# A change to a kernel

A Trainium2 kernel in raw Bass. Each change is traced through the code before it is run; then its result is given, and at the end why.

## The inputs

From the reference program:

~~~python
kernel_name = 'mk_prb_d2_jaxref_r4_fd5a7d'
~~~

The reference program's inputs, by name, type and shape:

~~~text
L0_attn_x: float32 [8, 512, 256]
L0_attn_W_DQ: float32 [128, 16]
L0_attn_W_UQ: float32 [16, 128]
L0_attn_W_DKV: float32 [256, 16]
L0_attn_W_UKV: float32 [32, 256]
L0_attn_W_QR: float32 [64, 16]
L0_attn_W_KR: float32 [64, 16]
L0_attn_W_O: float32 [16, 16]
L0_attn_q_norm_w: float32 [16]
L0_attn_k_norm_w: float32 [16]
L0_ffn_router_weight: float32 [8, 256]
L0_ffn_router_bias: float32 [8]
L0_ffn_gate_up_proj: float32 [8, 1024, 256]
L0_ffn_gate_up_proj_bias: float32 [8, 1024]
L0_ffn_down_proj: float32 [8, 256, 512]
L0_ffn_down_proj_bias: float32 [8, 256]
L1_attn_Wq: float32 [256, 256]
L1_attn_Wk: float32 [256, 256]
L1_attn_Wv: float32 [256, 256]
L1_attn_Wo: float32 [256, 256]
L1_ffn_ln1_w: float32 [256]
L1_ffn_ln2_w: float32 [256]
L1_ffn_Wq: float32 [256, 256]
L1_ffn_Wk: float32 [256, 64]
L1_ffn_Wv: float32 [256, 64]
L1_ffn_Wo: float32 [256, 256]
L1_ffn_Wr: float32 [256, 8]
L1_ffn_Wg: float32 [8, 256, 512]
L1_ffn_Wu: float32 [8, 256, 512]
L1_ffn_Wd: float32 [8, 512, 256]
~~~

## The kernel

This version passes the check below. Parts that the changes do not touch are left out, as marked.

~~~python
from contextlib import ExitStack
import numpy as np
import concourse.bass as bass
from concourse import mybir
P = 128
F32 = mybir.dt.float32
F32R = mybir.dt.float32r
BF16 = mybir.dt.bfloat16
I32 = mybir.dt.int32
ALU = mybir.AluOpType
ACT = mybir.ActivationFunctionType
AX = mybir.AxisListType
RMAX = bass.bass_isa.ReduceOp.max
B, T, D = 8, 512, 256
H, HD = 16, 16
HKV = 4
E, F = 8, 512
NT = T // P
DC = D // P
FC = F // P
NP = H // 2
NTOK = B * T
NCH = NTOK // 512
SW = 64
SHIFT = 3 * HD
MASKED = -1.0e30
LN_EPS, QK_EPS, RMS_EPS = 1e-5, 1.1920929e-07, 1e-5
ALPHA, LIMIT = 1.702, 7.0
NEWTON = 21
Q_UNITS = []
K_UNITS = []
# ... lines 32 to 34 left out
NU = len(Q_UNITS)
PT_AT = {0: 0, 1: 512, 3: 896, 2: 1024}
PT_W = 1280
class Chain:
    def __init__(self, eng, sem):
        self.eng, self.sem, self.n = eng, sem, 0
    def __call__(self, ins):
        self.n += 1
        ins.then_inc(self.sem, 1)
        self.eng.wait_ge(self.sem, self.n)
class Ring:
    def __init__(self, banks):
        self.banks, self.uses, self.at = banks, [], {}
    def add(self, name, engine):
        self.at[name] = len(self.uses)
        self.uses.append(engine)
    def bank(self, name):
        return self.banks[self.at[name] % len(self.banks)]
    def full(self, name):
        return self.at[name] + 1
    def before(self, name):
        n = self.at[name] - len(self.banks)
        if n < 0:
            return None
        return self.uses[n], self.uses[:n + 1].count(self.uses[n])
def bcast(ap, axis, n):
    shape = list(ap.shape)
    shape.insert(axis, n)
    return ap.unsqueeze(axis).broadcast_to(shape)
def program(nc, dram, outs):
    ctx = ExitStack()
    with ctx:
        build(nc, dram, outs, ctx)
def build(nc, dram, outs, ctx):
    def sb(name, shape, dt=F32, stack=ctx):
        if stack is not ctx:
            name = f"{name}_{nc.next_id()}"
        return stack.enter_context(nc.sbuf_tensor(name, shape, dt))
# ... lines 73 to 75 left out
    x1_dram = nc.dram_tensor("x1_scratch", [NTOK, D], F32).ap()
    z_dram = nc.dram_tensor("z_scratch", [NTOK, D], F32).ap()
    x1_rows = x1_dram.rearrange("(b t p) d -> b p t d", p=P, t=NT)
    z_rows = z_dram.rearrange("(b t p) d -> b p t d", p=P, t=NT)
    banks = [ctx.enter_context(nc.psum_tensor(f"bank{i}", [P, 512], F32)) for i in range(8)]
    x_banks, gate_bank, up_bank, down_bank = banks[0:2], banks[2], banks[3], banks[4]
    ident = sb("ident", [P, P])
    ident_bf = sb("ident_bf", [P, P], BF16)
    masks_bf = sb("masks_bf", [P, 2, P], BF16)
    halves = sb("halves", [P, 2, 34])
    tie = sb("tie", [P, E, E])
    flag = sb("flag", [P, 8])
    flag_all = sb("flag_all", [P, 8])
    flag_int = sb("flag_int", [P, 1], I32)
    combine = sb("combine", [P, B * NT, E])
    acc = sb("acc", [P, B * NT, D])
    rest_h = sb("rest_h", [P, DC, NTOK], F32R)
    rest_l = sb("rest_l", [P, DC, NTOK], F32R)
    V = sb("V", [P, NT, H, HD + 1])
    xb = sb("xb", [P, NT, D])
    xT = sb("xT", [P, DC, T])
    qkr = sb("qkr", [P, NT, 3, D])
    small = sb("small", [P, 64])
    rt = sb("rt", [P, 8, NT * E])
    def sem_maker():
        made = []
        def new(name):
            s = nc.alloc_semaphore(f"{name}_{nc.next_id()}")
            made.append(s)
            return s
        def done():
            nc.clear_and_free_semaphores(made)
            nc.all_engine_barrier()
        return new, done
    def setup():
        new, done = sem_maker()
        with ExitStack() as st:
            masks = sb("masks", [P, 2, P], F32, st)
            loaded, cast, filled = new("loaded"), new("cast"), new("filled")
            with nc.Block() as block:
                @block.sync
                def _(sp):
                    sp.dma_start(ident[:, :], dram["c_ident"]).then_inc(loaded, 16)
                    sp.dma_start(masks[:, :, :], dram["c_masks"]).then_inc(loaded, 16)
                    sp.dma_start(halves[:, :, :], dram["c_halves"]).then_inc(loaded, 16)
                    sp.dma_start(tie[:, :, :], dram["c_tie"]).then_inc(loaded, 16)
                    for b in range(B):
                        sp.dma_start(acc[:, NT * b:NT * (b + 1), :], x_rows[b]).then_inc(loaded, 16)
                    sp.wait_ge(loaded, 16 * (4 + B))
                @block.vector
                def _(dve):
                    dve.memset(V[:, :, :, HD:HD + 1], 1.0).then_inc(filled, 1)
                    dve.memset(flag[:, :], 0.0).then_inc(filled, 1)
                    dve.wait_ge(loaded, 16 * (4 + B))
                    dve.tensor_copy(ident_bf[:, :], ident[:, :]).then_inc(cast, 1)
                    dve.tensor_copy(masks_bf[:, :, :], masks[:, :, :]).then_inc(cast, 1)
                    dve.wait_ge(cast, 2)
                    dve.wait_ge(filled, 2)
            done()
    def fold(weights):
        new, done = sem_maker()
        with ExitStack() as st:
            dq = sb("f_dq", [P, P], F32, st)
            uq = sb("f_uq", [P, HD], F32, st)
            dkv = sb("f_dkv", [P, 2, P], F32, st)
            ukv = sb("f_ukv", [P, 2, 2 * HD], F32, st)
            kr = sb("f_kr", [64, P], F32, st)
            qr = sb("f_qr", [64, HD], F32, st)
            wo = sb("f_wo", [HD, HD], F32, st)
            av = sb("f_av", [HD, P], F32, st)
            four = sb("f_four", [P, 4, HD], F32, st)
            bm = sb("f_bm", [P, 8], F32, st)
            loaded, products, copied, value = new("loaded"), new("products"), new("copied"), new("value")
            ps, pv = banks[0], banks[1]
            with nc.Block() as block:
                @block.sync
                def _(sp):
                    for to, name in ((dq, "dq"), (uq, "uq"), (dkv, "dkv"), (ukv, "ukv"), (kr, "kr"),
                                     (qr, "qr"), (wo, "wo"), (bm, "c_block")):
                        sp.dma_start(to[tuple(slice(None) for _ in to.shape)], dram[name]).then_inc(loaded, 16)
                @block.tensor
                def _(pe):
                    pe.wait_ge(loaded, 16 * 8)
                    pe.matmul(ps[:, 0:16], dq[:, :], uq[:, :], start=True, stop=True)
                    for c in range(2):
                        pe.matmul(ps[:, 16:32], dkv[:, c, :], ukv[:, c, 0:HD], start=(c == 0), stop=(c == 1))
                    pe.matmul(ps[:, 32:48], kr[:, :], qr[:, :], start=True, stop=True)
                    for c in range(2):
                        mm = pe.matmul(pv[0:HD, 0:P], ukv[:, c, HD:2 * HD], dkv[:, c, :],
                                       start=(c == 0), stop=(c == 1))
                    mm.then_inc(products, 1)
                    pe.wait_ge(value, 1)
                    pe.matmul(ps[:, 48:64], av[:, :], wo[:, :], start=True, stop=True).then_inc(products, 1)
                @block.vector
                def _(dve):
                    dve.wait_ge(products, 1)
                    dve.tensor_copy(av[:, :], pv[0:HD, 0:P]).then_inc(value, 1)
                    dve.wait_ge(products, 2)
                    dve.tensor_copy(four[:, :, :], ps[:, 0:64].rearrange("p (m o) -> p m o", m=4)).then_inc(copied, 1)
                    dve.wait_ge(copied, 1)
                    for m in range(4):
                        dve.tensor_tensor(weights[:, m, :].rearrange("p (h o) -> p h o", o=HD),
                                          bcast(four[:, m, :], 1, 8), bcast(bm[:, :], 2, HD),
                                          ALU.mult).then_inc(copied, 1)
                    dve.wait_ge(copied, 5)
            done()
    def rms_rows(dve, act, chain, sem_in, sem_out):
        pass
    def router(dve, chain, logits, k, exp_ready, exp_done):
        lg = rt[:, 0, :].rearrange("p (t e) -> p t e", e=E)
        return lg
    def iteration(it, kind, moe, mem, general=False):
# ... lines 188 to 192 left out
        at = bass.ds(it * NT, NT)
        at_tok = bass.ds(it * T, T)
        X = Ring(x_banks)
# ... lines 196 to 224 left out
        S = Ring(s_banks)
# ... lines 226 to 238 left out
        dve_step, act_step, pool_step = new("dve_step"), new("act_step"), new("pool_step")
        loaded, stored, x1_saved = new("loaded"), new("stored"), new("x1_saved")
        var_ready, std_ready, xn_ready = new("var_ready"), new("std_ready"), new("xn_ready")
        ms_ready, rms_ready = new("ms_ready"), new("rms_ready")
        sq_ready, xT_ready = new("sq_ready"), new("xT_ready")
        proj_ready, qk_ready = new("proj_ready"), new("qk_ready")
        qk_ms, qk_std = new("qk_ms"), new("qk_std")
# ... lines 246 to 248 left out
        cT_ready, h_ready, hms_ready, hstd_ready, hn_ready = (
            new("cT_ready"), new("h_ready"), new("hms_ready"), new("hstd_ready"), new("hn_ready"))
# ... lines 251 to 258 left out
        ctxt = qkr[:, :, 2, :]
        norm_in = xb
        block = nc.Block()
        with block as block:
            @block.sync
            def _(sp):
                if kind in ("mla", "spm"):
                    src = x_rows if kind == "mla" else x1_rows
                    sp.dma_start(xb[:, :, :], src[it]).then_inc(loaded, 16)
                if kind == "gqa":
                    sp.dma_start(x1_rows[it], acc[:, at, :]).then_inc(x1_saved, 16)
                if moe:
                    sp.wait_ge(gu_split, 4)
                    sp.dma_start(mem["raw"][:, 0:FC * D], mem["dn_dram"][it]).then_inc(dn_loaded, 16)
                    sp.wait_ge(dn_split, 2)
                    sp.dma_start(mem["raw"][:, :], mem["gu_dram"][it]).then_inc(gu_next, 16)
                if kind == "spm":
                    sp.wait_ge(x_full, X.full("Tx1"))
                    sp.dma_start(xb[:, :, :], x1_rows[it]).then_inc(loaded, 16)
                    sp.wait_ge(h_ready, 2)
                    sp.dma_start(z_rows[it], qkr[:, :, 0, :]).then_inc(stored, 16)
                    sp.wait_ge(stored, 16)
                if kind == "gqa":
                    sp.wait_ge(x1_saved, 16)
                if moe:
                    sp.wait_ge(gu_next, 16)
            @block.gpsimd
            def _(pool):
                chain = Chain(pool, pool_step)
                def low(m):
                    j = m % FC
                    pool.wait_ge(ah_ready, m + 1)
                    pool.tensor_tensor(mem["al"][:, j, :], mem["t"][m % 2][:, :], mem["ah"][:, j, :].bitcast(F32),
                                       ALU.subtract).then_inc(al_ready, 1)
                def stack(p):
                    if p == 0:
                        pool.wait_ge(qk_ready, 1)
                    if p >= 1:
                        pool.wait_ge(x_full, X.full(f"Tk{p - 1}"))
                    if p >= 2:
                        pool.wait_ge(x_full, X.full(f"Ta{p - 2}"))
                    qs, ks = mem["qst"][p % 2], mem["kst"]
                    q = qkr[:, :, 0, 2 * HD * p:2 * HD * (p + 1)].rearrange("p t (j d) -> p t j d", j=2)
                    if kind == "gqa":
                        g = p // (NP // HKV)
                        k = bcast(qkr[:, :, 1, HD * g:HD * (g + 1)], 2, 2)
                    else:
                        k = qkr[:, :, 1, 2 * HD * p:2 * HD * (p + 1)].rearrange("p t (j d) -> p t j d", j=2)
                    pool.tensor_copy(qs[:, :, :, 0:HD].bitcast(F32R), q).then_inc(pool_step, 1)
                    pool.tensor_copy(ks[:, :, :, 0:HD].bitcast(F32R), k).then_inc(pool_step, 1)
                    chain.n += 2
                    pool.wait_ge(pool_step, chain.n)
                    pool.tensor_tensor(qs[:, :, :, HD:2 * HD], q, qs[:, :, :, 0:HD], ALU.subtract).then_inc(pool_step, 1)
                    pool.tensor_tensor(ks[:, :, :, 2 * HD:3 * HD], k, ks[:, :, :, 0:HD], ALU.subtract).then_inc(pool_step, 1)
                    pool.tensor_copy(qs[:, :, :, 2 * HD:3 * HD], qs[:, :, :, 0:HD]).then_inc(pool_step, 1)
                    chain.n += 3
                    pool.wait_ge(pool_step, chain.n)
                    pool.tensor_copy(ks[:, :, :, HD:2 * HD], ks[:, :, :, 0:HD]).then_inc(stack_ready, 1)
                if attn:
                    if moe:
                        low(0)
                    stack(0)
                    if moe:
                        low(1)
                        low(2)
                    stack(1)
                    for p in range(NP):
                        c = p + 1
                        if moe:
                            low(FC * c - 1)
                        if p + 2 < NP:
                            stack(p + 2)
                        if moe and c < NCH:
                            for j in range(FC - 1):
                                low(FC * c + j)
            @block.scalar
            def _(act):
                if moe:
                    for q in range(4):
                        act.activation(mem["guh"][:, 512 * q:512 * (q + 1)], mem["raw"][:, 512 * q:512 * (q + 1)],
                                       ACT.Copy).then_inc(gu_high, 1)
                act.wait_ge(var_ready, 1)
                act.activation(small[:, 4:8], small[:, 0:4], ACT.Sqrt).then_inc(std_ready, 1)
                if kind == "gqa":
                    act.wait_ge(xn_ready, 4)
                    for t in range(NT):
                        act.activation(ctxt[:, t, :], xb[:, t, :], ACT.Square,
                                       accum_out=small[:, 16 + t:17 + t]).then_inc(sq_ready, 1)
                    act.wait_ge(ms_ready, 1)
                    act.activation(small[:, 20:24], small[:, 16:20], ACT.Sqrt).then_inc(rms_ready, 1)
                def gate(m):
                    if mem["layer"] == 0:
                        act.wait_ge(g_used, m + 1)
                        if m >= 1:
                            act.wait_ge(a_ready, m)
                        act.activation(mem["th"][:, :], mem["gc"][:, :], ACT.Tanh,
                                       scale=ALPHA / 2).then_inc(th_ready, 1)
                    else:
                        act.wait_ge(g_full, m + 1)
                        if m >= 2:
                            act.wait_ge(a_ready, m - 1)
                        act.activation((mem["gc"], mem["th"])[m % 2][:, :], gate_bank[:, :],
                                       ACT.Silu).then_inc(g_used, 1)
                def high(m):
                    act.wait_ge(a_ready, m + 1)
                    if m >= FC:
                        act.wait_ge(y_full, 2 * (m // FC))
                    act.activation(mem["ah"][:, m % FC, :], mem["t"][m % 2][:, :], ACT.Copy).then_inc(ah_ready, 1)
                def down_high():
                    act.wait_ge(dn_loaded, 16)
                    for q in range(2):
                        act.activation(mem["dnh"][:, 512 * q:512 * (q + 1)], mem["raw"][:, 512 * q:512 * (q + 1)],
                                       ACT.Copy).then_inc(dn_high, 1)
                def take(name, to, frm, scale=1.0, sem=None, release=True):
                    act.wait_ge(x_full, X.full(name))
                    return act.activation(to, frm, ACT.Copy, scale=scale)
# ... lines 375 to 390 left out
                if attn:
# ... lines 392 to 410 left out
                        else:
                            act.activation(qkr[:, t, 0, :], a[:, 0:D], ACT.Copy, scale=scale).then_inc(proj_ready, 1)
                            act.activation(qkr[:, t, 1, 0:64], a[:, D:D + 64], ACT.Copy).then_inc(proj_ready, 1)
                            act.activation(V[:, t, 0:HKV, 0:HD],
                                           a[:, D + 64:D + 128].rearrange("p (h o) -> p h o", o=HD),
                                           ACT.Copy).then_inc(x_act, 1)
                    if kind == "mla":
                        act.wait_ge(qk_ms, 1)
                        act.activation(mem["qkn"][:, :], mem["qkn"][:, :], ACT.Sqrt).then_inc(qk_std, 1)
                    if moe:
                        high(1)
                        gate(2)
                        high(2)
                        gate(3)
                    def take_q(p):
                        act.wait_ge(x_full, X.full(f"Tq{p}"))
                        act.activation(mem["qsT"][:, :], X.bank(f"Tq{p}")[:, :], ACT.Copy).then_inc(x_act, 1)
                    def probabilities(p):
                        if p >= 1:
                            act.wait_ge(x_full, X.full(f"O{p - 1}"))
                        for u in range(NU):
                            unit, bank = K_UNITS[u], S.bank(("k", p, u))
                            act.wait_ge(s_full, S.full(("k", p, u)))
                            j, first = unit[0][0], PT_AT[unit[0][1]]
                            width = sum(w for _, _, _, w in unit)
                            to, frm = mem["pt"][:, j, first:first + width], bank[:, 0:width]
                            act.activation(to, frm, ACT.Relu if kind == "spm" else ACT.Exp).then_inc(s_act, 1)
                    take_q(0)
                    for p in range(NP):
# ... lines 440 to 458 left out
                            gate(FC * c + 3)
                    if kind != "mla":
                        for c in range(DC):
                            act.wait_ge(x_full, X.full(f"Tc{c}"))
                            act.activation(xT[:, c, :], X.bank(f"Tc{c}")[:, :], ACT.Copy).then_inc(x_act, 1)
                if kind == "gqa":
                    act.wait_ge(h_ready, 4)
                    for t in range(NT):
                        act.activation(qkr[:, t, 0, :], ctxt[:, t, :], ACT.Square,
                                       accum_out=small[:, 32 + t:33 + t]).then_inc(sq_ready, 1)
                    act.wait_ge(hms_ready, 1)
                    act.activation(small[:, 36:40], small[:, 32:36], ACT.Sqrt).then_inc(hstd_ready, 1)
                    for c in range(DC):
                        act.wait_ge(x_full, X.full(f"Th{c}"))
                        act.activation(xT[:, c, :], X.bank(f"Th{c}")[:, :], ACT.Copy,
                                       scale=mem["ln"][:, 2 + c:3 + c]).then_inc(xT_ready, 1)
                        act.wait_ge(xT_ready, c + 1)
                        act.activation(rest_h[:, c, at_tok], xT[:, c, :], ACT.Copy).then_inc(rest_hi, 1)
# ... lines 477 to 483 left out
            def _(dve):
                chain = Chain(dve, dve_step)
                if moe:
                    for q in range(4):
                        dve.wait_ge(gu_high, q + 1)
                        sl = slice(512 * q, 512 * (q + 1))
                        dve.tensor_tensor(mem["gul"][:, sl], mem["raw"][:, sl], mem["guh"][:, sl].bitcast(F32),
                                          ALU.subtract).then_inc(gu_split, 1)
                    dve.tensor_copy(mem["ce"][:, :], combine[:, :, bass.ds(it, 1)]).then_inc(picked, 1)
                    if mem["layer"] == 0:
                        dve.tensor_copy(mem["be"][:, :], mem["biases"][:, bass.ds(it, 1), :]).then_inc(picked, 1)
# ... lines 495 to 499 left out
                for t in range(NT):
                    dve.bn_stats(small[:, 40 + 6 * t:46 + 6 * t] if t < 4 else None, src[t]).then_inc(dve_step, 1)
                chain.n += NT
                dve.wait_ge(dve_step, chain.n)
                for t in range(NT):
                    dve.bn_aggr(small[:, 8 + 2 * t:10 + 2 * t], small[:, 40 + 6 * t:46 + 6 * t]).then_inc(dve_step, 1)
                chain.n += NT
                dve.wait_ge(dve_step, chain.n)
                mean_var = small[:, 8:16].rearrange("p (t two) -> p t two", two=2)
                dve.tensor_scalar(small[:, 0:4], mean_var[:, :, 1], LN_EPS, None, ALU.add).then_inc(var_ready, 1)
                dve.wait_ge(std_ready, 1)
                chain(dve.reciprocal(small[:, 4:8], small[:, 4:8]))
                for t in range(NT):
                    dve.tensor_scalar(xb[:, t, :], src[t], small[:, 8 + 2 * t:9 + 2 * t], small[:, 4 + t:5 + t],
                                      ALU.subtract, ALU.mult).then_inc(xn_ready, 1)
                if kind == "gqa":
                    dve.wait_ge(sq_ready, NT)
                    dve.tensor_scalar(small[:, 16:20], small[:, 16:20], 1.0 / D, RMS_EPS, ALU.mult,
                                      ALU.add).then_inc(ms_ready, 1)
                    dve.wait_ge(rms_ready, 1)
                    dve.wait_ge(xn_ready, NT)
                    chain(dve.reciprocal(small[:, 24:28], small[:, 20:24]))
                    for t in range(NT):
                        dve.tensor_scalar(ctxt[:, t, :], xb[:, t, :], small[:, 24 + t:25 + t], None,
                                          ALU.mult).then_inc(xn_ready, 1)
                def hidden(m):
                    j = m % FC
                    t = mem["t"][m % 2]
                    if m == 0 and mem["layer"] == 0:
                        dve.wait_ge(picked, 2)
                    if mem["layer"] == 0:
                        dve.wait_ge(g_full, m + 1)
                        if m >= 1:
                            dve.wait_ge(a_ready, m)
                        dve.tensor_scalar(mem["gc"][:, :], gate_bank[:, :], mem["be"][:, j:j + 1], LIMIT,
                                          ALU.add, ALU.min).then_inc(g_used, 1)
                    dve.wait_ge(u_full, m + 1)
                    if m >= 2:
                        dve.wait_ge(al_ready, m - 1)
                    if mem["layer"] == 0:
                        dve.tensor_scalar(t[:, :], up_bank[:, :], mem["be"][:, FC + j:FC + j + 1], LIMIT + 1.0,
                                          ALU.add, ALU.min).then_inc(u_used, 1)
                        dve.wait_ge(th_ready, m + 1)
                        chain(dve.scalar_tensor_tensor(mem["gc"][:, :], mem["th"][:, :], 1.0, mem["gc"][:, :],
                                                       ALU.add, ALU.mult))
                        dve.wait_ge(u_used, m + 1)
                        dve.scalar_tensor_tensor(t[:, :], t[:, :], 1.0 - LIMIT, mem["gc"][:, :],
                                                 ALU.max, ALU.mult).then_inc(a_ready, 1)
                    else:
                        dve.wait_ge(g_used, m + 1)
                        dve.tensor_tensor(t[:, :], (mem["gc"], mem["th"])[m % 2][:, :], up_bank[:, :],
                                          ALU.mult).then_inc(a_ready, 1)
                def down_low():
                    for q in range(2):
                        dve.wait_ge(dn_high, q + 1)
                        sl = slice(512 * q, 512 * (q + 1))
                        dve.tensor_tensor(mem["dnl"][:, sl], mem["raw"][:, sl], mem["dnh"][:, sl].bitcast(F32),
                                          ALU.subtract).then_inc(dn_split, 1)
                def add_down(c, half):
                    if c == 0 and half == 0:
                        dve.wait_ge(picked, 1)
                    dve.wait_ge(y_full, 2 * c + half + 1)
                    for i in range(2):
                        n = NT * c + 2 * half + i
                        ins = dve.scalar_tensor_tensor(acc[:, n, :], down_bank[:, D * i:D * (i + 1)],
                                                       mem["ce"][:, n:n + 1], acc[:, n, :], ALU.mult, ALU.add)
                    ins.then_inc(y_used, 1)
# ... lines 567 to 570 left out
                if kind == "mla":
# ... lines 572 to 575 left out
                        dve.tensor_tensor(flat[:, 0:2 * D].rearrange("p (m o) -> p m o", m=2), qkr[:, t, 0:2, :],
                                          qkr[:, t, 0:2, :], ALU.mult).then_inc(dve_step, 1)
                        chain.n += 1
                        dve.wait_ge(dve_step, chain.n)
                        chain(dve.tensor_reduce(mem["qkn"][:, 2 * H * t:2 * H * (t + 1)],
                                                flat[:, 0:2 * D].rearrange("p (h o) -> p h o", o=HD), AX.X, ALU.add))
                    dve.tensor_scalar(mem["qkn"][:, :], mem["qkn"][:, :], 1.0 / HD, QK_EPS, ALU.mult,
                                      ALU.add).then_inc(qk_ms, 1)
                    dve.wait_ge(qk_std, 1)
                    chain(dve.reciprocal(mem["qkn"][:, :], mem["qkn"][:, :]))
                    r = mem["qkn"][:, :].rearrange("p (t m h) -> p t m h", t=NT, m=2)
                    chain(dve.tensor_scalar(r[:, :, 0, :], r[:, :, 0, :], 0.25, None, ALU.mult))
                    for t in range(NT):
                        v = qkr[:, t, 0:2, :].rearrange("p m (h o) -> p (m h) o", o=HD)
                        dve.tensor_tensor(v, v, bcast(mem["qkn"][:, 2 * H * t:2 * H * (t + 1)], 2, HD),
                                          ALU.mult).then_inc(dve_step, 1)
                    chain.n += NT
                    dve.wait_ge(dve_step, chain.n)
# ... lines 594 to 600 left out
                if kind == "gqa":
                    dve.wait_ge(proj_ready, 2 * NT)
                    dve.wait_ge(x_act, X.before("Ta0")[1] - 1 if False else 2 + NT)
                    for part, heads in ((0, H), (1, HKV)):
                        for t in range(NT):
# ... lines 606 to 617 left out
                            dve.tensor_tensor(v[:, :, 0, :], v[:, :, 0, :], tmp[:, :, 0, :],
                                              ALU.subtract).then_inc(dve_step, 1)
                            chain(dve.tensor_tensor(v[:, :, 1, :], v[:, :, 1, :], tmp[:, :, 1, :], ALU.add))
                            chain.n += 1
                            dve.wait_ge(dve_step, chain.n)
                    dve.tensor_scalar(small[:, 0:1], small[:, 0:1], 1.0, None, ALU.mult).then_inc(qk_ready, 1)
                if kind == "spm":
                    dve.wait_ge(x_act, X.before("Ta0")[1] if False else 2 + 2 * NT)
                    dve.wait_ge(proj_ready, NT)
                    dve.tensor_scalar(small[:, 0:1], small[:, 0:1], 1.0, None, ALU.mult).then_inc(qk_ready, 1)
                if moe:
                    hidden(2)
                    hidden(3)
                def take_k(p):
                    dve.wait_ge(x_full, X.full(f"Tk{p}"))
                    dve.tensor_copy(mem["ksT"][p % 2][:, :], X.bank(f"Tk{p}")[:, :]).then_inc(x_dve, 1)
                def shift(p, between=None):
                    st, qs = mem["st"], mem["qst"][p % 2]
                    top = mem.get("top")
# ... lines 637 to 660 left out
                    else:
                        z = top[:, 0, :, :]
                        dve.tensor_tensor(top[:, 1, :, :], z, z[:, :, 0:1].broadcast_to([P, 8, 8]), ALU.subtract).then_inc(dve_step, 1)
                        chain.n += 1
                        dve.wait_ge(dve_step, chain.n)
# ... lines 666 to 684 left out
                    chain(dve.tensor_copy(qs[:, :, :, SHIFT].bitcast(F32R), rv))
                    dve.tensor_tensor(qs[:, :, :, SHIFT + 1], rv, qs[:, :, :, SHIFT], ALU.subtract).then_inc(shift_ready, 1)
                def newton(p, held, st):
                    with dve.Fori(0, NEWTON):
# ... lines 689 to 705 left out
                def heads_out(p):
                    dve.wait_ge(x_full, X.full(f"N{p}"))
                    o = X.bank(f"N{p}")[:, 0:4 * 64].rearrange("p (t n) -> p t n", t=NT)[:, :, 0:34] \
                        .rearrange("p t (j d) -> p t j d", j=2)
                    to = ctxt[:, :, 2 * HD * p:2 * HD * (p + 1)].rearrange("p t (j d) -> p t j d", j=2)
                    if kind == "spm":
                        dve.tensor_copy(to, o[:, :, :, 0:HD]).then_inc(x_dve, 1)
                    else:
                        rec = mem["rec"][:, :].rearrange("p (t j) -> p t j", j=2)
                        chain(dve.reciprocal(rec, o[:, :, :, HD]))
                        dve.tensor_tensor(to, o[:, :, :, 0:HD], bcast(rec, 3, HD), ALU.mult).then_inc(x_dve, 1)
                if attn:
                    take_k(0)
# ... lines 719 to 740 left out
                    if kind == "mla":
                        dve.wait_ge(y_used, 2 * NCH)
                        dve.tensor_tensor(acc[:, at, :], acc[:, at, :], ctxt, ALU.add).then_inc(ctx_ready, 1)
                    else:
                        dve.tensor_scalar(small[:, 1:2], small[:, 1:2], 1.0, None, ALU.mult).then_inc(ctx_ready, 1)
                        for n in range(2):
                            y = X.bank(f"Y{n}")[:, :].rearrange("p (t d) -> p t d", t=2)
                            dve.wait_ge(x_full, X.full(f"Y{n}"))
                            if kind == "spm":
                                dve.wait_ge(loaded, 32)
                                dve.tensor_tensor(qkr[:, 2 * n:2 * n + 2, 0, :], y, xb[:, 2 * n:2 * n + 2, :],
                                                  ALU.add).then_inc(h_ready, 1)
                            else:
                                dve.tensor_tensor(ctxt[:, 2 * n:2 * n + 2, :], y, xb[:, 2 * n:2 * n + 2, :],
                                                  ALU.add).then_inc(x_dve, 1)
                                dve.wait_ge(x_dve, X.uses[:X.full(f"Y{n}")].count("dve"))
                                dve.tensor_scalar(ctxt[:, 2 * n:2 * n + 2, :], ctxt[:, 2 * n:2 * n + 2, :], 100.0, -100.0,
                                                  ALU.min, ALU.max).then_inc(h_ready, 1)
                if kind == "gqa":
                    dve.wait_ge(x1_saved, 16)
                    dve.wait_ge(h_ready, 2)
                    dve.tensor_copy(acc[:, at, :], ctxt).then_inc(h_ready, 1)
                    dve.tensor_scalar(small[:, 1:2], small[:, 1:2], 1.0, None, ALU.mult).then_inc(h_ready, 1)
                    dve.wait_ge(sq_ready, 2 * NT)
                    dve.tensor_scalar(small[:, 32:36], small[:, 32:36], 1.0 / D, RMS_EPS, ALU.mult,
                                      ALU.add).then_inc(hms_ready, 1)
                    dve.wait_ge(hstd_ready, 1)
                    chain(dve.reciprocal(small[:, 28:32], small[:, 36:40]))
                    for t in range(NT):
                        dve.tensor_scalar(xb[:, t, :], ctxt[:, t, :], small[:, 28 + t:29 + t], None,
                                          ALU.mult).then_inc(hn_ready, 1)
                if routed:
                    name = "Th" if kind == "gqa" else "Tx"
                    for c in range(DC):
                        dve.wait_ge(rest_hi, c + 1)
                        dve.wait_ge(xT_ready, c + 1)
                        dve.tensor_tensor(rest_l[:, c, at_tok], xT[:, c, :], rest_h[:, c, at_tok].bitcast(F32),
                                          ALU.subtract).then_inc(x_dve, 1)
                    dve.wait_ge(x_full, X.full("R"))
                    lg = rt[:, 0, :].rearrange("p (t e) -> p t e", e=E)
# ... lines 781 to 796 left out
                    dve.tensor_tensor(rt[:, 4, :].rearrange("p (t e) -> p t e", e=E), lg, bcast(rt[:, 3, 0:NT], 2, E),
                                      ALU.subtract).then_inc(lg_ready, 1)
                    dve.wait_ge(exp_ready, 1)
                    chain(dve.tensor_tensor(rt[:, 5, :], rt[:, 5, :], rt[:, 2, :], ALU.mult))
# ... lines 801 to 806 left out
                    dve.tensor_scalar(combine[:, at, :], rt[:, 6, :].rearrange("p (t e) -> p t e", e=E),
                                      0.5 if kind == "none" else 1.0, None, ALU.mult).then_inc(cc_ready, 1)
                    if kind == "none":
                        for n in range(2):
# ... lines 811 to 815 left out
            def _(pe):
                def take(name):
                    former = X.before(name)
                    if former:
                        pe.wait_ge(x_rel[former[0]], former[1])
                    return X.bank(name)
                def up(m):
                    c, j = m // FC, m % FC
                    for bank, full, used, first in ((gate_bank, g_full, g_used, 0), (up_bank, u_full, mem["u_rel"](u_used, a_ready), F)):
                        if m >= 1:
                            pe.wait_ge(used, m)
                        terms = [(w, x, k) for w, x in ((mem["guh"], rest_h), (mem["guh"], rest_l), (mem["gul"], rest_h))
                                 for k in range(DC)]
                        for n, (w, x, k) in enumerate(terms):
                            col = 2 * F * k + first + P * j
                            mm = pe.matmul(bank[:, :], w[:, col:col + P], x[:, k, 512 * c:512 * (c + 1)],
                                           start=(n == 0), stop=(n == len(terms) - 1))
                        mm.then_inc(full, 1)
# ... lines 834 to 848 left out
                def turn(name, blocks):
                    bank = take(name)
                    for n, b in enumerate(blocks):
                        mm = pe.transpose(bank[:, P * n:P * (n + 1)], b, ident[:, :])
                    mm.then_inc(x_full, 1)
                if moe:
                    pe.wait_ge(gu_split, 4)
                    up(0)
                pe.wait_ge(xn_ready, 2 * NT if kind == "gqa" else NT)
                rows_in = ctxt if kind == "gqa" else xb
                for c in range(DC):
                    turn(f"Tx{c}", [rows_in[:, t, P * c:P * (c + 1)] for t in range(NT)])
                if moe:
                    up(1)
                def scores(which, p, u):
# ... lines 864 to 883 left out
                def counts(ring, name, who):
                    return ring.uses[:ring.full(name)].count(who)
# ... lines 886 to 909 left out
                    def turn_q(name, p):
                        turn(name, [mem["qst"][p % 2][:, t, :, :].rearrange("p j n -> p (j n)") for t in range(NT)])
                    def turn_k(p):
                        turn(f"Tk{p}", [mem["kst"][:, t, :, :].rearrange("p j n -> p (j n)") for t in range(NT)])
# ... lines 914 to 1011 left out
    def load(pairs, fills=()):
        new, done = sem_maker()
        loaded, filled = new("loaded"), new("filled")
        with nc.Block() as block:
            @block.sync
            def _(sp):
                for to, frm in pairs:
                    sp.dma_start(to, frm).then_inc(loaded, 16)
                sp.wait_ge(loaded, 16 * len(pairs))
            @block.vector
            def _(dve):
                for to, value in fills:
                    dve.memset(to, value).then_inc(filled, 1)
                if fills:
                    dve.wait_ge(filled, len(fills))
        done()
    def attention_buffers(st, kind):
        mem = {
            "qst": [sb(f"qst{i}", [P, NT, 2, SW], F32, st) for i in range(2)],
            "kst": sb("kst", [P, NT, 2, SW], F32, st),
            "qsT": sb("qsT", [P, T], F32R, st),
            "ksT": [sb(f"ksT{i}", [P, T], F32R, st) for i in range(2)],
            "qaT": sb("qaT", [P, T], F32R, st),
# ... lines 1035 to 1067 left out
        mem = {"wr": sb("wr", [P, DC, E], F32, st), "rb": sb("rb", [P, E], F32, st), "db": sb("db", [E, D], F32, st),
               "cT": sb("cT", [E, T], F32, st), "big": sb("big", [P, 2, NT * E * E], F32, st)}
# ... lines 1070 to 1073 left out
        mem, pairs, fills = attention_buffers(st, "mla")
        mem["w"] = sb("w_mla", [P, 4, P], F32, st)
        mem["qkn"] = sb("qkn", [P, NT * 2 * H], F32, st)
        mem["qkw"] = sb("qkw", [P, 2, HD], F32, st)
        mem["biases"] = sb("biases", [P, E, 2 * FC], F32, st)
        mem["be"] = sb("be", [P, 2 * FC], F32, st)
# ... lines 1080 to 1085 left out
        one = new("one")
        with nc.Block() as block:
            @block.vector
            def _(dve):
                dve.tensor_scalar(mem["biases"][:, :, FC:2 * FC], mem["biases"][:, :, FC:2 * FC], 1.0, None,
                                  ALU.add).then_inc(one, 1)
                dve.wait_ge(one, 1)
# ... lines 1093 to 1096 left out
        mem, pairs, fills = attention_buffers(st, "gqa")
# ... lines 1098 to 1108 left out
        mem, pairs, fills = attention_buffers(st, "spm")
# ... lines 1110 to 1117 left out
    with nc.Block() as block:
        @block.gpsimd
        def _(pool):
            pool.partition_all_reduce(flag_all[:, :], flag[:, :], P, RMAX).then_inc(reduced, 1)
        @block.vector
        def _(dve):
            dve.wait_ge(reduced, 1)
            dve.reduce_max(flag[:, 0:1], flag_all[:, :], AX.X).then_inc(folded, 1)
            dve.wait_ge(folded, 1)
            dve.tensor_copy(flag_int[:, :], flag[:, 0:1]).then_inc(turned, 1)
            dve.wait_ge(turned, 1)
# ... lines 1129 to 1143 left out
    with nc.Fori(0, B) as it:
        new, done = sem_maker()
        loaded, clipped, summed, stored = new("loaded"), new("clipped"), new("summed"), new("stored")
        at = bass.ds(it * NT, NT)
        with nc.Block() as block:
            @block.sync
            def _(sp):
                sp.dma_start(xb[:, :, :], z_rows[it]).then_inc(loaded, 16)
                sp.wait_ge(loaded, 16)
                sp.wait_ge(summed, 1)
                sp.dma_start(out_rows[it], xb[:, :, :]).then_inc(stored, 16)
                sp.wait_ge(stored, 16)
            @block.vector
            def _(dve):
                dve.tensor_scalar(qkr[:, :, 0, :], acc[:, at, :], 100.0, -100.0, ALU.min, ALU.max).then_inc(clipped, 1)
                dve.wait_ge(clipped, 1)
                dve.wait_ge(loaded, 16)
                dve.tensor_tensor(xb[:, :, :], xb[:, :, :], qkr[:, :, 0, :], ALU.add).then_inc(summed, 1)
        done()
def kernel(**inputs):
# ... lines 1164 to 1166 left out
    def chunks(w):
        return np.ascontiguousarray(w.reshape(-1, P, w.shape[-1]).transpose(1, 0, 2))
    def experts(w):
        return np.ascontiguousarray(w.reshape(E, -1, P, w.shape[-1]).transpose(0, 2, 1, 3).reshape(E, P, -1))
    def everywhere(v):
        return np.ascontiguousarray(np.broadcast_to(v, (P,) + v.shape))
# ... lines 1173 to 1182 left out
    data = {
# ... lines 1184 to 1189 left out
        "c_keep": everywhere(np.stack([np.tile(np.r_[f4(0), np.ones(7, f4)], 8), np.tile(np.arange(1, 9, dtype=f4), 8)])),
        "c_rope": np.ascontiguousarray(rope.reshape(NT, P, 2, HD // 2).transpose(1, 0, 2, 3)),
        "dq": np.tile(a["L0_attn_W_DQ"], (1, 8)),
        "uq": a["L0_attn_W_UQ"].T,
        "dkv": chunks(np.tile(a["L0_attn_W_DKV"], (1, 8))),
        "ukv": chunks(a["L0_attn_W_UKV"].T),
        "kr": np.tile(a["L0_attn_W_KR"], (1, 8)),
# ... lines 1197 to 1216 left out
    dram = {k[3:]: nc.dram_tensor(k, list(v.shape), mybir.dt.from_np(v.dtype), kind="ExternalInput").ap()
            for k, v in data.items()}
    outs = {"out": nc.dram_tensor("out", [NTOK, D], F32, kind="ExternalOutput").ap()}
# ... lines 1220 to 1223 left out
~~~

## The check

Each version is built for the chip and then run in the instruction-level simulator with its race detector on. The run must end, and the outputs must be finite and agree with the reference within bounds. A version can fail by a data race, a semaphore race, a deadlock, NaN or inf, wrong values, a read of memory that it has not written, or a refusal by the build. The simulator fills memory that was never written with NaN and refuses most reads of bytes that still belong to an earlier tile.

## Change 1, to the kernel above

~~~diff
--- before.py
+++ after.py
@@ -314,9 +314,17 @@
                     chain.n += 3
                     pool.wait_ge(pool_step, chain.n)
                     pool.tensor_copy(ks[:, :, :, HD:2 * HD], ks[:, :, :, 0:HD]).then_inc(stack_ready, 1)
+                def rsqrt(to, frm, ready, done_sem):
+                    pool.wait_ge(*ready)
+                    pool.tensor_scalar(to, frm, -0.5, None, ALU.pow).then_inc(done_sem, 1)
+                rsqrt(small[:, 4:8], small[:, 0:4], (var_ready, 1), std_ready)
+                if kind == "gqa":
+                    rsqrt(small[:, 20:24], small[:, 16:20], (ms_ready, 1), rms_ready)
                 if attn:
                     if moe:
                         low(0)
+                    if kind == "mla":
+                        rsqrt(mem["qkn"][:, :], mem["qkn"][:, :], (qk_ms, 2), qk_std)
                     stack(0)
                     if moe:
                         low(1)
@@ -331,21 +339,17 @@
                         if moe and c < NCH:
                             for j in range(FC - 1):
                                 low(FC * c + j)
+                if kind == "gqa":
+                    pool.wait_ge(x1_saved, 16)
+                    pool.wait_ge(h_ready, 2)
+                    rsqrt(small[:, 28:32], small[:, 36:40], (hms_ready, 1), hstd_ready)
+                    pool.tensor_copy(acc[:, at, :], ctxt).then_inc(pool_step, 1)
             @block.scalar
             def _(act):
                 if moe:
                     for q in range(4):
                         act.activation(mem["guh"][:, 512 * q:512 * (q + 1)], mem["raw"][:, 512 * q:512 * (q + 1)],
                                        ACT.Copy).then_inc(gu_high, 1)
-                act.wait_ge(var_ready, 1)
-                act.activation(small[:, 4:8], small[:, 0:4], ACT.Sqrt).then_inc(std_ready, 1)
-                if kind == "gqa":
-                    act.wait_ge(xn_ready, 4)
-                    for t in range(NT):
-                        act.activation(ctxt[:, t, :], xb[:, t, :], ACT.Square,
-                                       accum_out=small[:, 16 + t:17 + t]).then_inc(sq_ready, 1)
-                    act.wait_ge(ms_ready, 1)
-                    act.activation(small[:, 20:24], small[:, 16:20], ACT.Sqrt).then_inc(rms_ready, 1)
                 def gate(m):
                     if mem["layer"] == 0:
                         act.wait_ge(g_used, m + 1)
@@ -414,9 +418,6 @@
                             act.activation(V[:, t, 0:HKV, 0:HD],
                                            a[:, D + 64:D + 128].rearrange("p (h o) -> p h o", o=HD),
                                            ACT.Copy).then_inc(x_act, 1)
-                    if kind == "mla":
-                        act.wait_ge(qk_ms, 1)
-                        act.activation(mem["qkn"][:, :], mem["qkn"][:, :], ACT.Sqrt).then_inc(qk_std, 1)
                     if moe:
                         high(1)
                         gate(2)
@@ -462,12 +463,10 @@
                             act.wait_ge(x_full, X.full(f"Tc{c}"))
                             act.activation(xT[:, c, :], X.bank(f"Tc{c}")[:, :], ACT.Copy).then_inc(x_act, 1)
                 if kind == "gqa":
-                    act.wait_ge(h_ready, 4)
                     for t in range(NT):
+                        act.wait_ge(h_ready, t // 2 + 1)
                         act.activation(qkr[:, t, 0, :], ctxt[:, t, :], ACT.Square,
                                        accum_out=small[:, 32 + t:33 + t]).then_inc(sq_ready, 1)
-                    act.wait_ge(hms_ready, 1)
-                    act.activation(small[:, 36:40], small[:, 32:36], ACT.Sqrt).then_inc(hstd_ready, 1)
                     for c in range(DC):
                         act.wait_ge(x_full, X.full(f"Th{c}"))
                         act.activation(xT[:, c, :], X.bank(f"Th{c}")[:, :], ACT.Copy,
@@ -508,20 +507,18 @@
                 mean_var = small[:, 8:16].rearrange("p (t two) -> p t two", two=2)
                 dve.tensor_scalar(small[:, 0:4], mean_var[:, :, 1], LN_EPS, None, ALU.add).then_inc(var_ready, 1)
                 dve.wait_ge(std_ready, 1)
-                chain(dve.reciprocal(small[:, 4:8], small[:, 4:8]))
+                if kind == "gqa":
+                    chain(dve.tensor_tensor(small[:, 16:20], small[:, 4:8], small[:, 4:8], ALU.mult))
+                    chain(dve.tensor_tensor(small[:, 16:20], small[:, 16:20], mean_var[:, :, 1], ALU.mult))
+                    dve.tensor_scalar(small[:, 16:20], small[:, 16:20], RMS_EPS, None, ALU.add).then_inc(ms_ready, 1)
+                    dve.wait_ge(rms_ready, 1)
+                    chain(dve.tensor_tensor(small[:, 24:28], small[:, 20:24], small[:, 4:8], ALU.mult))
+                    for t in range(NT):
+                        dve.tensor_scalar(ctxt[:, t, :], src[t], small[:, 8 + 2 * t:9 + 2 * t], small[:, 24 + t:25 + t],
+                                          ALU.subtract, ALU.mult).then_inc(xn_ready, 1)
                 for t in range(NT):
                     dve.tensor_scalar(xb[:, t, :], src[t], small[:, 8 + 2 * t:9 + 2 * t], small[:, 4 + t:5 + t],
                                       ALU.subtract, ALU.mult).then_inc(xn_ready, 1)
-                if kind == "gqa":
-                    dve.wait_ge(sq_ready, NT)
-                    dve.tensor_scalar(small[:, 16:20], small[:, 16:20], 1.0 / D, RMS_EPS, ALU.mult,
-                                      ALU.add).then_inc(ms_ready, 1)
-                    dve.wait_ge(rms_ready, 1)
-                    dve.wait_ge(xn_ready, NT)
-                    chain(dve.reciprocal(small[:, 24:28], small[:, 20:24]))
-                    for t in range(NT):
-                        dve.tensor_scalar(ctxt[:, t, :], xb[:, t, :], small[:, 24 + t:25 + t], None,
-                                          ALU.mult).then_inc(xn_ready, 1)
                 def hidden(m):
                     j = m % FC
                     t = mem["t"][m % 2]
@@ -579,12 +576,11 @@
                         dve.wait_ge(dve_step, chain.n)
                         chain(dve.tensor_reduce(mem["qkn"][:, 2 * H * t:2 * H * (t + 1)],
                                                 flat[:, 0:2 * D].rearrange("p (h o) -> p h o", o=HD), AX.X, ALU.add))
-                    dve.tensor_scalar(mem["qkn"][:, :], mem["qkn"][:, :], 1.0 / HD, QK_EPS, ALU.mult,
-                                      ALU.add).then_inc(qk_ms, 1)
+                    r = mem["qkn"][:, :].rearrange("p (t m h) -> p t m h", t=NT, m=2)
+                    for m, by in ((0, 16.0), (1, 1.0)):
+                        dve.tensor_scalar(r[:, :, m, :], r[:, :, m, :], by / HD, by * QK_EPS, ALU.mult,
+                                          ALU.add).then_inc(qk_ms, 1)
                     dve.wait_ge(qk_std, 1)
-                    chain(dve.reciprocal(mem["qkn"][:, :], mem["qkn"][:, :]))
-                    r = mem["qkn"][:, :].rearrange("p (t m h) -> p t m h", t=NT, m=2)
-                    chain(dve.tensor_scalar(r[:, :, 0, :], r[:, :, 0, :], 0.25, None, ALU.mult))
                     for t in range(NT):
                         v = qkr[:, t, 0:2, :].rearrange("p m (h o) -> p (m h) o", o=HD)
                         dve.tensor_tensor(v, v, bcast(mem["qkn"][:, 2 * H * t:2 * H * (t + 1)], 2, HD),
@@ -751,21 +747,18 @@
                                 dve.tensor_tensor(qkr[:, 2 * n:2 * n + 2, 0, :], y, xb[:, 2 * n:2 * n + 2, :],
                                                   ALU.add).then_inc(h_ready, 1)
                             else:
+                                dve.wait_ge(xn_ready, 2 * NT)
                                 dve.tensor_tensor(ctxt[:, 2 * n:2 * n + 2, :], y, xb[:, 2 * n:2 * n + 2, :],
                                                   ALU.add).then_inc(x_dve, 1)
                                 dve.wait_ge(x_dve, X.uses[:X.full(f"Y{n}")].count("dve"))
                                 dve.tensor_scalar(ctxt[:, 2 * n:2 * n + 2, :], ctxt[:, 2 * n:2 * n + 2, :], 100.0, -100.0,
                                                   ALU.min, ALU.max).then_inc(h_ready, 1)
                 if kind == "gqa":
-                    dve.wait_ge(x1_saved, 16)
                     dve.wait_ge(h_ready, 2)
-                    dve.tensor_copy(acc[:, at, :], ctxt).then_inc(h_ready, 1)
-                    dve.tensor_scalar(small[:, 1:2], small[:, 1:2], 1.0, None, ALU.mult).then_inc(h_ready, 1)
-                    dve.wait_ge(sq_ready, 2 * NT)
-                    dve.tensor_scalar(small[:, 32:36], small[:, 32:36], 1.0 / D, RMS_EPS, ALU.mult,
+                    dve.wait_ge(sq_ready, NT)
+                    dve.tensor_scalar(small[:, 36:40], small[:, 32:36], 1.0 / D, RMS_EPS, ALU.mult,
                                       ALU.add).then_inc(hms_ready, 1)
                     dve.wait_ge(hstd_ready, 1)
-                    chain(dve.reciprocal(small[:, 28:32], small[:, 36:40]))
                     for t in range(NT):
                         dve.tensor_scalar(xb[:, t, :], ctxt[:, t, :], small[:, 28 + t:29 + t], None,
                                           ALU.mult).then_inc(hn_ready, 1)
@@ -854,7 +847,7 @@
                 if moe:
                     pe.wait_ge(gu_split, 4)
                     up(0)
-                pe.wait_ge(xn_ready, 2 * NT if kind == "gqa" else NT)
+                pe.wait_ge(xn_ready, NT)
                 rows_in = ctxt if kind == "gqa" else xb
                 for c in range(DC):
                     turn(f"Tx{c}", [rows_in[:, t, P * c:P * (c + 1)] for t in range(NT)])
~~~

### Trace

1. The hunks, in diff order.
- Pool: new `rsqrt` (wait, `tensor_scalar` with `ALU.pow`, increment). It is used on `small[:, 4:8]` for all kinds, on `small[:, 20:24]` for gqa and on `mem["qkn"]` for mla, the last placed after `low(0)` and before `stack(0)`.
- Pool tail for gqa: waits on `x1_saved` and `h_ready`, `rsqrt` of `small[:, 36:40]` into `small[:, 28:32]`, then a copy of `ctxt` into `acc[:, at, :]` incrementing `pool_step`.
- Scalar: the first Sqrt, the four gqa Squares of `xb`, the second Sqrt, the `qkn` Sqrt and the last Sqrt go. The later Squares wait for `h_ready` 1,1,2,2.
- Vector: gqa forms the mean square from the variance, writes `ctxt` directly from `src`, then `xb`. The mla scaling is folded into two `tensor_scalar` operations. Reciprocals go.
- Vector: new wait `xn_ready` 8 before the residual. The `acc` copy and the dummy operation go; `sq_ready` is now awaited at 4.
- Tensor: `xn_ready` is awaited at `NT` for every kind.

2. First normalisation. Vector writes `small[:, 0:4]` and increments `var_ready`. Pool runs `rsqrt(small[:, 4:8], small[:, 0:4], (var_ready, 1), std_ready)`, and Vector waits `std_ready` 1. The result is (var+eps)^-0.5, which Sqrt plus reciprocal gave. Both operands are SBUF fp32 `[P,4]`, so the rule against Pool touching PSUM is kept. Can Vector's later `small[:, 0:1]` write overtake Pool's read? Vector has already passed `std_ready` 1 by then.

3. Does the early Pool wait make a cycle in moe? Before `var_ready`, Vector needs only `gu_high` from Scalar plus the loading of `xb`. Scalar issues the four `gu_high` copies first, with no wait on Pool. `hidden(2)` is the first hidden step to need `al_ready` 1, and it stands after the normalisation. No edge returns to Pool here.

4. gqa arithmetic. Vector chains `small[16:20] = r*r`, then times variance, then adds `RMS_EPS`. The mean square of (x-mean)*r over the row is var*r², so this matches the removed Squares to rounding. Each producer is waited: two through `chain`, the third through `ms_ready` to Pool and `rms_ready` back. `chain(... small[:, 24:28] ...)` waits before the scalar-pointer use. The Trainium skill's VectorE page warns that a `[P,1]` statistic used by the next instruction without a semaphore is stale; each such statistic here is behind a wait.

5. `ctxt` is now `(src - mean) * small[24:28]`, equal to the old xb times the RMS reciprocal. The four `ctxt` writes increment `xn_ready` to 4, then the four `xb` writes take it to 8. Does Tensor's wait at 4 cover `ctxt`? All eight increments come from Vector, a strict FIFO engine, and the first four are the `ctxt` writes for gqa. For the other kinds the first four are `xb`, which is `rows_in`. The wait guards the right rows.

6. `xb` in gqa may still be under writing while Tensor transposes `ctxt`; these are different buffers. The next printed use of `xb` is `y + xb`, behind `dve.wait_ge(xn_ready, 2 * NT)`, value 8, exactly reached. Scalar no longer reads `xb`, so no Scalar read remains against the later `xb` overwrite.

7. mla. Each `tensor_reduce` is chained before the new pair. For m=0: 16·sum/16 + 16·eps, raised to -0.5, equals 0.25 times the plain result; m=1 is plain. `r` covers `[P,4,2,16]` = 128 columns, disjoint by m. The increments are two and Pool waits `(qk_ms, 2)`. The in-place pow uses the same pattern for input and output. Vector waits `qk_std` 1 before multiplying.

8. mla order on Pool: `low(0)` needs `ah_ready` 1, from Scalar's `high(0)`, whose place is left out but precedes the printed `high(1)`. Before the change, `stack(0)` waited behind `low(0)` for `qk_ready`, which comes after `qk_std`. Now Pool waits for `qk_ms` at the same place. Vector's path to `qk_ms` holds hidden steps 0 and 1 at most, since 2 and 3 are printed later, and those need no `al_ready`. `low(1)` after `stack(0)` serves `hidden(3)` (`al_ready` 2), also later. Scalar's lost wait only lets it reach `high(1)` sooner, behind `a_ready` 2. No cycle closes.

9. gqa tail. Residual n=0 gives `h_ready` 1 over tokens 0,1 and n=1 gives 2 over tokens 2,3. Scalar's t=0,1 wait 1 and t=2,3 wait 2: the right halves. Each Square writes `qkr[:, t, 0, :]`. Are Pool's q reads finished? The Y products depend on attention outputs, built from the stacks of all eight p, so they precede `h_ready` 1. The total of `sq_ready` is now 4, matching `dve.wait_ge(sq_ready, NT)`; the early Squares that made it 8 are gone. `h_ready` stops at 2 and no printed wait asks for more.

10. Vector writes `small[36:40]`, `hms_ready` 1; Pool's pow writes `small[28:32]`, `hstd_ready` 1; Vector uses `28+t`. `bn_stats` occupies columns 40 to 63, so no overlap. Pool's wait for `x1_saved` 16 depends only on SP's first gqa DMA, so it cannot block.

11. The moved `acc` copy. Its source `ctxt` is final at `h_ready` 2, awaited by Pool. SP's read of `acc[:, at, :]` is ended by `x1_saved` 16. If `src` is `acc` (its lines are left out), Vector's reads ended before `xn_ready` 8, which precedes the residual. Scalar's Squares and Vector's `xb` scaling only read `ctxt`. Nothing printed rereads `acc` in the rest of a gqa iteration; the loop that selects moe is not printed, but routing for layer 1 is produced in this kind, and layer 1's `add_down` into the same `acc` would have no meaning before it.

12. The copy increments `pool_step` and nobody waits for it. Is it loose when `done()` clears that semaphore? The clear stands after the block exit. All-engine barriers are described as drain plus wait, and the Trainium skill's PSUM page says a drain waits for the engine to go fully idle. If the block exit uses that barrier, the copy and its increment end before the clear and before the next iteration's `acc` accesses. The exit's body is not printed, and the printed blocks mostly end with an explicit wait, so this stays the weakest place.

13. Is Pool's eight-core independence a hazard? The new operations run per partition: the pow results and the copy stay in the partitions each core owns. The pow results are consumed by Vector through completion semaphores.

14. Weighing. Values, counts and waits close; no certain fault appears. The riskiest access is Pool's final write of `acc[:, at, :]`: `pool.wait_ge(h_ready, 2)` and `x1_saved` 16 close its front, and the drain at block exit is expected to close its back. The forecast is a pass.

Verdict before the run: it passes the check (chance of passing: 73 in 100).

### Result

The version was refused by the build.

~~~text
AssertionError: tensor_scalar on nc.gpsimd: op0=pow and op1=bypass must each be one of bypass, add, subtract, mult, max, min, is_equal, is_gt, is_ge, is_le, is_lt, the Pool engine's TENSOR_SCALAR op set (neuron-cc: NCC_IXCG966 "Instruction engine check failed (Pool)"; a bit-vector op pair is a Vector-engine-only form there, NCC_IBIR766). not_equal and the bit-vector ops run on nc.vector.tensor_scalar; divide, pow, mod and abs_max on neither engine's tensor_scalar
  line 1065, in build: iteration(it, "none", False, mem)
  line 285, in iteration: @block.gpsimd
  line 320, in _: rsqrt(small[:, 4:8], small[:, 0:4], (var_ready, 1), std_ready)
  line 319, in rsqrt: pool.tensor_scalar(to, frm, -0.5, None, ALU.pow).then_inc(done_sem, 1)
~~~

## Trying a fix

The message refuses `op0=pow` in `tensor_scalar` on `nc.gpsimd`. The change's helper `rsqrt` issues `pool.tensor_scalar(to, frm, -0.5, None, ALU.pow)`; its first call, on `small[:, 4:8]`, stops the build in `iteration(it, "none", False, mem)`. The calls on `small[:, 20:24]`, `mem["qkn"]` and `small[:, 28:32]` have the same slip. The message rules `pow` out of Vector's `tensor_scalar` too, so changing the engine is no cure. A repair must supply all four inverse roots with permitted operations. Scalar's `Sqrt` followed by Vector's `reciprocal` does so, as in the passing kernel. The variance formula, the folded factor 16, the direct `ctxt` write and Pool's `acc` copy stay. That copy also gets the completion wait it lacks, since no line awaits its `pool_step`.

~~~diff
--- before.py
+++ after.py
@@ -315,15 +315,7 @@
                     pool.wait_ge(pool_step, chain.n)
                     pool.tensor_copy(ks[:, :, :, HD:2 * HD], ks[:, :, :, 0:HD]).then_inc(stack_ready, 1)
-                def rsqrt(to, frm, ready, done_sem):
-                    pool.wait_ge(*ready)
-                    pool.tensor_scalar(to, frm, -0.5, None, ALU.pow).then_inc(done_sem, 1)
-                rsqrt(small[:, 4:8], small[:, 0:4], (var_ready, 1), std_ready)
-                if kind == "gqa":
-                    rsqrt(small[:, 20:24], small[:, 16:20], (ms_ready, 1), rms_ready)
                 if attn:
                     if moe:
                         low(0)
-                    if kind == "mla":
-                        rsqrt(mem["qkn"][:, :], mem["qkn"][:, :], (qk_ms, 2), qk_std)
                     stack(0)
                     if moe:
@@ -343,6 +335,5 @@
                     pool.wait_ge(x1_saved, 16)
                     pool.wait_ge(h_ready, 2)
-                    rsqrt(small[:, 28:32], small[:, 36:40], (hms_ready, 1), hstd_ready)
-                    pool.tensor_copy(acc[:, at, :], ctxt).then_inc(pool_step, 1)
+                    chain(pool.tensor_copy(acc[:, at, :], ctxt))
             @block.scalar
             def _(act):
@@ -351,4 +342,9 @@
                         act.activation(mem["guh"][:, 512 * q:512 * (q + 1)], mem["raw"][:, 512 * q:512 * (q + 1)],
                                        ACT.Copy).then_inc(gu_high, 1)
+                act.wait_ge(var_ready, 1)
+                act.activation(small[:, 4:8], small[:, 0:4], ACT.Sqrt).then_inc(std_ready, 1)
+                if kind == "gqa":
+                    act.wait_ge(ms_ready, 1)
+                    act.activation(small[:, 20:24], small[:, 16:20], ACT.Sqrt).then_inc(rms_ready, 1)
                 def gate(m):
                     if mem["layer"] == 0:
@@ -419,4 +415,7 @@
                                            a[:, D + 64:D + 128].rearrange("p (h o) -> p h o", o=HD),
                                            ACT.Copy).then_inc(x_act, 1)
+                    if kind == "mla":
+                        act.wait_ge(qk_ms, 2)
+                        act.activation(mem["qkn"][:, :], mem["qkn"][:, :], ACT.Sqrt).then_inc(qk_std, 1)
                     if moe:
                         high(1)
@@ -468,4 +467,6 @@
                         act.activation(qkr[:, t, 0, :], ctxt[:, t, :], ACT.Square,
                                        accum_out=small[:, 32 + t:33 + t]).then_inc(sq_ready, 1)
+                    act.wait_ge(hms_ready, 1)
+                    act.activation(small[:, 28:32], small[:, 36:40], ACT.Sqrt).then_inc(hstd_ready, 1)
                     for c in range(DC):
                         act.wait_ge(x_full, X.full(f"Th{c}"))
@@ -508,4 +509,5 @@
                 dve.tensor_scalar(small[:, 0:4], mean_var[:, :, 1], LN_EPS, None, ALU.add).then_inc(var_ready, 1)
                 dve.wait_ge(std_ready, 1)
+                chain(dve.reciprocal(small[:, 4:8], small[:, 4:8]))
                 if kind == "gqa":
                     chain(dve.tensor_tensor(small[:, 16:20], small[:, 4:8], small[:, 4:8], ALU.mult))
@@ -513,4 +515,5 @@
                     dve.tensor_scalar(small[:, 16:20], small[:, 16:20], RMS_EPS, None, ALU.add).then_inc(ms_ready, 1)
                     dve.wait_ge(rms_ready, 1)
+                    chain(dve.reciprocal(small[:, 20:24], small[:, 20:24]))
                     chain(dve.tensor_tensor(small[:, 24:28], small[:, 20:24], small[:, 4:8], ALU.mult))
                     for t in range(NT):
@@ -582,4 +585,5 @@
                                           ALU.add).then_inc(qk_ms, 1)
                     dve.wait_ge(qk_std, 1)
+                    chain(dve.reciprocal(mem["qkn"][:, :], mem["qkn"][:, :]))
                     for t in range(NT):
                         v = qkr[:, t, 0:2, :].rearrange("p m (h o) -> p (m h) o", o=HD)
@@ -760,4 +764,5 @@
                                       ALU.add).then_inc(hms_ready, 1)
                     dve.wait_ge(hstd_ready, 1)
+                    chain(dve.reciprocal(small[:, 28:32], small[:, 36:40] if False else small[:, 28:32]))
                     for t in range(NT):
                         dve.tensor_scalar(xb[:, t, :], ctxt[:, t, :], small[:, 28 + t:29 + t], None,
~~~

No `pow` remains, and each root has a full handoff: Vector to Scalar by the mean or variance semaphore, back by its root semaphore, then a chained `reciprocal`. The mla wait is 2, matching both increments of `qk_ms`. Scalar's waits stand where the passing kernel had them, so a new cycle is unlikely. Pool's last copy is now awaited. The main remaining risk is a count or an `acc` access in left-out lines that the moved copy disturbs. Chance of passing: 82 in 100.

The patched version passed the check.

The run confirms that the build accepts the version without `pow` and that outputs and ordering pass; the patched version was not run on a chip. The fault is cured for the check, but the change's move of the roots to Pool is given up and the reciprocals return. The wait added by `chain` was not tested alone, so "the completion wait it lacks" is not shown to be needed. `small[:, 36:40] if False else small[:, 28:32]` always selects `small[:, 28:32]`.

## Why change 1 failed

The rule that decides the case is that an ALU operation must be legal for the engine and the instruction form together. It comes from the build's message. The first refused call stands outside every `if kind`, so every iteration kind would meet it. Before the change, every printed square root was an `ACT.Sqrt` on Scalar followed by a Vector `reciprocal`, and the printed Pool block in `iteration` used only `tensor_copy` and `tensor_tensor` with `ALU.subtract`.

On a chip. The build refuses this version, so no program exists and nothing reaches a chip.

The trace in hindsight. Step 2 went wrong. It quoted `rsqrt(small[:, 4:8], small[:, 0:4], (var_ready, 1), std_ready)` and tested legality only by "Both operands are SBUF fp32 `[P,4]`". Operand memory and dtype were checked; the pairing of `tensor_scalar`, Pool and `ALU.pow` was assumed legal. Steps 7 and 10 reused the operation on the same assumption, and step 14's "no certain fault appears" rests on it and is false. `ALU.pow` was new to the printed Pool block, which gave a reason to ask.

Step 11 closed the `acc` question partly by saying `add_down` "would have no meaning", which is an inference and not a line. Step 12 called the last `acc` copy the weakest place. The patched version adds a wait there, so its pass does not settle whether the copy was safe without one. Steps 7 and 9 recount correctly: two `qk_ms` increments, and a `sq_ready` total of 4.

To carry over. When a change moves arithmetic to another engine, check the triple of engine, instruction form and ALU op for each new instruction, as well as operand memory and dtype. Here pow was refused in Pool's `tensor_scalar`, though the operands themselves were in SBUF and fp32.
